# A change to a kernel

A Trainium2 kernel in raw Bass. Each change is traced through the code before it is run; then its result is given, and at the end why.

## The inputs

The reference program's inputs, by name, type and shape:

~~~text
L0_attn_x: float32 [16, 512, 256]
L0_attn_Wq: float32 [256, 256]
L0_attn_Wkv_short: float32 [256, 512]
L0_attn_Wkv_long: float32 [256, 512]
L0_attn_Wo: float32 [256, 256]
L0_attn_mix_weight: float32 []
L0_attn_decay_factor: float32 []
L0_ffn_wf: float32 [256, 256]
L0_ffn_uf: float32 [256, 256]
L0_ffn_bf: float32 [256]
L0_ffn_wi: float32 [256, 256]
L0_ffn_ui: float32 [256, 256]
L0_ffn_bi: float32 [256]
L0_ffn_wc: float32 [256, 256]
L0_ffn_uc: float32 [256, 256]
L0_ffn_bc: float32 [256]
L0_ffn_wo: float32 [256, 256]
L0_ffn_uo: float32 [256, 256]
L0_ffn_bo: float32 [256]
L0_ffn_in_c: float32 [256]
~~~

## The kernel

This version passes the check below. Parts that the changes do not touch are left out, as marked.

~~~python
import concourse.bass as bass
from concourse import mybir
from concourse.alu_op_type import AluOpType as ALU
from contextlib import ExitStack
F32 = mybir.dt.float32
F32R = mybir.dt.float32r
BF16 = mybir.dt.bfloat16
ACT = mybir.ActivationFunctionType
B, L, H = 16, 512, 256
P = 128
NH = 16
HD = H // NH
TC = L // P
KC = H // P
GH = 4
GATES = 3
UNITS = 2 * NH // GH
SLOTS = UNITS * TC
RING = 4
# ... lines 20 to 25 stand in the diff
BIAS_ROW = 3 * HD
NB = 2 * (TC - 1) + 1
MAX_ROW = BIAS_ROW + NB
ROWS = MAX_ROW + 2
HALF = P // 2
# ... lines 31 to 44 stand in the diff
    value = b * per + k
    if isinstance(value, int) and value <= 0:
        return
    eng.wait_ge(sem, value)
# ... lines 49 to 59 stand in the diff
        pb = lambda n, s: ctx.enter_context(nc.psum_tensor(n, s, F32))
# ... lines 61 to 69 stand in the diff
        vals = sb("vals", [P, TC, 2, 2, VHALF])
        maxes = sb("maxes", [P, 2, 2, GH // 2, TC])
        shift_rows = sb("shift_rows", [GH * TC, 2, P], F32R)
        pv_sb = sb("pv_sb", [P, 2, L])
        rden = sb("rden", [P, 2, TC, GH])
        o_att = [sb(f"o_att{a}", [P, TC, NH, HD]) for a in range(2)]
        o_sum = sb("o_sum", [P, TC, H])
        ot_h, ot_l = sb("ot_h", [P, KC, L], F32R), sb("ot_l", [P, KC, L], F32R)
        res = sb("res", [P, TC, H])
        stats, mv = sb("stats", [P, TC, 6]), sb("mv", [P, TC, 2])
# ... lines 80 to 88 left out
        stage = probs[:, :, :, :].rearrange("p a h n -> p (a h n)")
        st_q = stage[:, 0:512].rearrange("p (k n) -> p k n", k=KC)
        st_kv = [stage[:, 512 + 1024 * a:1536 + 1024 * a].rearrange("p (k n) -> p k n", k=KC) for a in range(2)]
        st_o = stage[:, 2560:3072].rearrange("p (k n) -> p k n", k=KC)
        rows_in = o_sum[:, :, :].rearrange("p t n -> p (t n)")
        rows_tmp = res[:, :, :].rearrange("p t n -> p (t n)")
        rows_out = ot_h[:, :, :].rearrange("p k n -> p (k n)")
        rows_h = ot_l[:, :, :].rearrange("p k n -> p (k n)")
# ... lines 97 to 114 stand in the diff
                   (w_hi[:, 1, :, :], w_lo[:, 1, :, :], st_kv[0][:, :, 0:H], 1.0),
                   (w_hi[:, 2, :, :], w_lo[:, 2, :, :], st_kv[1][:, :, 0:H], INV)]
        weights += [(wv_hi[:, k, :, a, :], wv_lo[:, k, :, a, :], st_kv[a][:, k, H:2 * H].rearrange("p (f n) -> p f n", f=2),
                     (LONG, SHORT)[a]) for a in range(2) for k in range(KC)]
        weights += [(w_hi[:, 3, :, :], w_lo[:, 3, :, :], st_o, 1.0)]
        block = ctx.enter_context(nc.Block())
        @block.sync
        def _(sp):
            copy_words = lambda dst, src: sp.dma_start(dst.bitcast(F32), src.bitcast(F32))
            for dst, src in ((st_q, Wq.rearrange("(k p) n -> p k n", p=P)), (st_kv[0], Wkl.rearrange("(k p) n -> p k n", p=P)),
# ... lines 125 to 128 left out
                sp.dma_start(dst, src).then_inc(const_in, 16)
            sp.wait_ge(rows_made, N_ROWS)
            for i in range(RING):
                for at in (0, HALF):
                    copy_words(q_op[i][at + BIAS_ROW:at + MAX_ROW, :, :],
                               rows_h[0:NB, 0:L].unsqueeze(1).to_broadcast([NB, GH // 2, L])).then_inc(rows_set, 16)
                    copy_words(k_op[i][at + BIAS_ROW:at + ROWS, :, :],
                               rows_out[0:NR, i % 2 * L:(i % 2 + 1) * L].unsqueeze(1).to_broadcast([NR, GH // 2, L])).then_inc(rows_set, 16)
            def load_rows(dst, h, part, half, pos, order, s):
                at = pos + HD * h
                for r, src in enumerate(order):
                    to = HALF * (h % 2) + HD * r
# ... lines 141 to 158 stand in the diff
                for s in range(SLOTS):
                    first = isinstance(b, int) and b == -1
                    if s % 4 == 0 and not (first and s == 20) or first and s == 18:
                        for h in range(GH):
                            load_k(*unit_of(b, (s + 3) // 4 + 3), h)
                    if s % 8 == 2:
# ... lines 165 to 182 stand in the diff
            for g in range(GATES):
                sp.dma_start(shared.stage_w[:, g, :, :], wx[g].rearrange("(k p) n -> p k n", p=P)).then_inc(shared.wx_in, 16)
            for g in range(GATES):
                sp.dma_start(shared.stage_u[:, g, :, :], uc[g].rearrange("(k p) n -> p k n", p=P)).then_inc(shared.uc_in, 16)
            sp.dma_start(shared.bias_in[:, :, :], gate_bias).then_inc(shared.params_in, 16)
            sp.dma_start(shared.c_in[:, :], in_c).then_inc(shared.params_in, 16)
            sp.dma_start(shared.bo_row[:, :], bo.unsqueeze(0).to_broadcast([P, H])).then_inc(shared.params_in, 16)
        @block.gpsimd
        def _(pool):
            for n, value in ((0, EPS), (1, -0.5), (2, -1.0)):
                pool.memset(consts[:, n, :], value).then_inc(ln_step, 1)
# ... lines 194 to 204 stand in the diff
                    pool.tensor_tensor(rstd[:, :], veps[:, :], consts[:, 1, :], ALU.pow).then_inc(ln_step, 1)
                    pool.tensor_tensor(nmr[:, :], mv[:, :, 0], consts[:, 2, :], ALU.mult).then_inc(ln_step, 1)
                    wait(pool, ln_step, bb, 4, 3 + 3)
                    pool.tensor_tensor(nmr[:, :], nmr[:, :], rstd[:, :], ALU.mult).then_inc(ln_step, 1)
# ... lines 209 to 215 stand in the diff
            for hi, _, value, factor in weights:
                act.activation(hi, value, ACT.Copy, scale=factor).then_inc(w_hi_done, 1)
            def exp_pair(b, s, hp):
                wait(act, b_full, b, 2 * SLOTS, 2 * s + hp + 1)
                wait(act, pv_full, b, SLOTS, s - 1)
# ... lines 221 to 249 stand in the diff
                    part_or_values(b, s)
                    if exists(b):
                        exp_pair(b, s, 1)
                    if 0 <= s - NORM_SLOT < TC and exists(b - 1):
                        t = s - NORM_SLOT
                        wait(act, ln_step, b - 1, 4, 3 + 4)
                        act.activation(res[:, t, :], res[:, t, :], ACT.Identity, bias=nmr[:, t:t + 1],
                                       scale=rstd[:, t:t + 1]).then_inc(normed, 1)
                        if t == TC - 1:
                            wait(act, normed, b - 1, TC, TC)
                            act.dma_start(x1[b - 1].rearrange("(t p) n -> p t n", p=P), res[:, :, :]).then_inc(x1_stored, 16)
                    if s % 4 == 0:
                        bb, u = (b, s // 4 - 1) if s else (b - 1, UNITS - 1)
                        if exists(bb):
                            wait(act, pv_full, bb, SLOTS, 4 * u + 4)
                            act.activation(pv_sb[:, u % 2, :], pv_ps[:, :], ACT.Copy).then_inc(pv_copied, 1)
            bodies(body)
        @block.vector
        def _(dve):
# ... lines 269 to 295 left out
            dve.memset(vals[:, :, :, :, :], 1.0).then_inc(ones_set, 1)
            dve.wait_ge(const_in, 12 * 16)
            dve.wait_ge(exp_mix, 1)
            shares_and_scales()
            def weights_rest(pieces):
                for n in pieces:
                    hi, lo, value, factor = weights[n]
                    dve.wait_ge(w_hi_done, n + 1)
                    dve.scalar_tensor_tensor(lo, value, factor, hi.bitcast(F32), ALU.mult, ALU.subtract).then_inc(w_lo_done, 1)
            weights_rest(range(3))
# ... lines 306 to 311 stand in the diff
                        rows_of_bias()
                    if isinstance(b, int) and b == -1 and s == 13:
                        weights_rest(range(3, len(weights)))
                        dve.tensor_scalar(tri_b[:, :, :, :], tri_sb[:, :, :, :], R, None, ALU.mult).then_inc(setup, 1)
                        dve.tensor_copy(eye_b[:, :], eye_sb[:, :]).then_inc(setup, 1)
                    if s == 22 and exists(b - 1):
                        wait(dve, bn_done, b - 1, TC, TC)
                    bb, u = unit_of(b, (s + AHEAD) // 4)
                    def reduce(hp, bb=bb, u=u, s=s):
                        if exists(bb):
                            wait(dve, a_full, bb, 8 * UNITS, 8 * u + 2 * (s % 4) + hp + 1)
# ... lines 323 to 362 stand in the diff
                            dve.bn_aggr(mv[:, t, :], stats[:, t, :]).then_inc(mv_done, 1)
            bodies(body)
# ... lines 365 to 375 stand in the diff
                for half in range(2):
                    yield pe.matmul(bank[:, P * chunk + HALF * half:P * chunk + HALF * half + HALF], tri_b[at:at + HALF, which, half, :],
                                    eye_b[at:at + HALF, :], start=False, stop=last and half == 1)
            def scores_of(b, s, hp):
                u, c = s // 4, s % 4
                q, k = q_op[u // 2], k_op[u % RING]
                banks = pairs_ps[pair_of(b, s, 2 * hp)]
                if c == 0 and hp == 0:
                    wait(pe, shift_loaded[u % 2], b, 16 * UNITS // 2, 16 * (u // 2 + 1))
                if exists(unit_of(b, (s + AHEAD) // 4)[0]):
                    wait(pe, a_reduced, b, 2 * SLOTS, 2 * (s + AHEAD - 1) + hp + 1)
                else:
                    wait(pe, a_reduced, B, 2 * SLOTS, 0)
                    wait(pe, exp_done, b, 2 * SLOTS, 2 * s - 2 + hp)
                rows = MAX_ROW + 1 + u % 2
                for j in range(2):
                    last = pe.matmul(banks[:, j, :], k[HALF * j:HALF * j + rows, hp, P * c:P * c + P], q[HALF * j:HALF * j + rows, hp, :],
                                     start=True, stop=u % 2 == 0)
                return last, banks
            def scores_for_max(b, s, hp):
# ... lines 396 to 406 left out
                if exists(b):
                    wait(pe, exp_done, b, 2 * SLOTS, 2 * s + hp)
                else:
                    wait(pe, a_reduced, b, 2 * SLOTS, 2 * (s + AHEAD) - 2 + hp)
                for j in range(2):
                    at = HALF * j
                    last = pe.matmul(banks[:, j, :], q[at:at + MAX_ROW, hp, P * c:P * c + P], k[at:at + MAX_ROW, hp, :],
                                     start=True, stop=u % 2 == 0)
                return last, banks
            def diagonals(banks, which, c):
                for pair in zip(*(diagonal(banks[:, j, :], which, j, c, True) for j in range(2))):
                    last = pair[1]
# ... lines 419 to 434 left out
            def weigh(b, s):
                u, c = s // 4, s % 4
                g, att = u // 2, u % 2
                wait(pe, exp_done, b, 2 * SLOTS, 2 * s + 2)
                if c == 0:
                    wait(pe, pv_copied, b, UNITS, u)
                    if u in (0, UNITS // 2):
                        wait(pe, done["v"], b, 8, 4 if u == 0 else 8)
                for h in range(GH):
                    at = VW * (GH * (g % 2) + h)
# ... lines 445 to 505 stand in the diff
                    if exists(bb):
                        weigh(bb, ss)
            bodies(body)
class Shared:
    def __init__(self, nc, ctx):
        sb = lambda n, s: ctx.enter_context(nc.sbuf_tensor(n, s, F32))
        sem = lambda n: ctx.enter_context(nc.semaphore(n))
        self.ident = sb("ident_sb", [P, P])
        self.x_step = sb("x_step", [P, TC, H])
        self.bias_in, self.c_in, self.bo_row = sb("bias_in", [P, GATES, KC]), sb("c_in", [P, KC]), sb("bo_row", [P, H])
        self.probs = sb("probs", [P, 2, GH, L])
# ... lines 517 to 520 left out
        self.x1_stored, self.x_in, self.output_in, self.wx_in, self.uc_in, self.params_in = map(
            sem, ("x1_stored", "x_step_in", "output_in", "wx_in", "uc_in", "params_in"))
def recurrence_phase(nc, shared, x1, out):
    T = B
    ctx = ExitStack()
    with ctx:
        sb = lambda n, s, d=F32: ctx.enter_context(nc.sbuf_tensor(n, s, d))
        pb = lambda n, s: ctx.enter_context(nc.psum_tensor(n, s, F32))
        sem = lambda n: ctx.enter_context(nc.semaphore(n))
# ... lines 530 to 533 left out
        x_step, id_sb, x_in, bias_in = shared.x_step, shared.ident, shared.x_in, shared.bias_in
        xt_h, xt_l = sb("xs_h", [P, KC, L], F32R), sb("xs_l", [P, KC, L], F32R)
# ... lines 536 to 540 left out
        stats, mv = sb("stats2", [P, BACK, TC, 6]), sb("mv2", [P, BACK, TC, 2])
# ... lines 542 to 544 left out
        work = [pb(f"work2_{i}", [P, L]) for i in range(2)]
        w_hi, w_lo, biased, state_set, state_hi_set, xs_full, xs_hi, xs_lo = map(sem, (
            "w2_hi_done", "w2_lo_done", "biased", "state_set", "state_hi_set", "xs_full", "xs_hi", "xs_lo"))
        hp_full, hp_done, gate_full, gate_done, kept, gained, s_done, s_hi, s_lo = map(sem, (
            "hp_full", "hp_done", "gate_full", "gate_done", "kept", "gained", "s_done", "s_hi_done", "s_lo_done"))
        co_full, co_done, pool_added, dve_added, tanh_done, sum_done, bn_done, mv_done, ln_step, normed = map(sem, (
            "co_full", "co_done", "pool_added", "dve_added", "tanh_done", "sum_done", "bn2_done", "mv2_done", "ln2_step", "normed2"))
        in_back = [sem(f"in_back{i}") for i in range(BACK)]
        stored = [sem(f"stored{i}") for i in range(BACK)]
# ... lines 554 to 565 left out
        def _(sp):
# ... lines 567 to 578 left out
        def _(pool):
# ... lines 580 to 606 left out
        def _(act):
            def weight_hi(n):
                loaded, loads, hi, _, value, factor = pieces[n]
                act.wait_ge(loaded, 16 * loads)
                act.activation(hi, value, ACT.Copy, scale=factor).then_inc(w_hi, 1)
            def gate(t, n):
                k, g = n // GATES, n % GATES
                act.wait_ge(gate_full, t * 6 + n + 1)
                act.activation(act_out[:, k, g, :], gate_ps[n][:, :], ACT.Tanh, bias=bias[:, g, k:k + 1],
                               scale=0.5 if g < 2 else 1.0).then_inc(gate_done, 1)
# ... lines 617 to 662 left out
            def normalise(r, i):
                t = r * BACK + i
                act.wait_ge(ln_step, t * 4 + 3 + 4)
                for c in range(TC):
                    act.activation(summed[:, i, c, :], summed[:, i, c, :], ACT.Identity, bias=nmr[:, i, c:c + 1],
                                   scale=rstd[:, i, c:c + 1]).then_inc(normed, 1)
# ... lines 669 to 677 left out
        def _(dve):
            def weight_lo(n):
                _, _, hi, lo, value, factor = pieces[n]
                dve.wait_ge(w_hi, n + 1)
                dve.scalar_tensor_tensor(lo, value, factor, hi.bitcast(F32), ALU.mult, ALU.subtract).then_inc(w_lo, 1)
            def step_lo(t, k):
                dve.wait_ge(xs_hi, t * 2 + k + 1)
                dve.tensor_tensor(xt_l[:, k, :], work[k][:, :], xt_h[:, k, :].bitcast(F32), ALU.subtract).then_inc(xs_lo, 1)
            def keep_hpre(t):
                dve.wait_ge(hp_full, t * 2 + 2)
                dve.tensor_copy(hpre[:, t, 2:4, :], work[1][:, :].rearrange("p (c n) -> p c n", c=2)).then_inc(hp_done, 1)
            def keep_state(t, k):
                dve.wait_ge(gate_done, t * 6 + 3 * k + 1)
                dve.scalar_tensor_tensor(keep[:, k, :], act_out[:, k, 0, :], 1.0, state[:, k, :], ALU.add, ALU.mult).then_inc(kept, 1)
            def add_gain(t, k):
                dve.wait_ge(gate_done, t * 6 + 3 * k + 3)
                dve.scalar_tensor_tensor(gain[:, k, :], act_out[:, k, 1, :], 1.0, act_out[:, k, 2, :], ALU.add, ALU.mult).then_inc(gained, 1)
                dve.wait_ge(kept, t * 2 + k + 1)
                dve.wait_ge(gained, t * 2 + k + 1)
                dve.scalar_tensor_tensor(state[:, k, :], keep[:, k, :], 0.5, gain[:, k, :], ALU.mult, ALU.add).then_inc(s_done, 1)
# ... lines 698 to 703 stand in the diff
            dve.tensor_copy(bias[:, 2, :], bias_in[:, 2, :]).then_inc(biased, 1)
            step_lo(0, 0)
            step_lo(0, 1)
            weight_lo(0)
            weight_lo(1)
            keep_hpre(0)
            dve.wait_ge(state_set, 1)
            for k in range(KC):
                dve.tensor_scalar(state[:, k, :], gain[:, 0, :], shared.c_in[:, k:k + 1], None, ALU.mult).then_inc(state_set, 1)
            dve.wait_ge(state_set, 1 + KC)
            dve.tensor_copy(s_h[:, :, :], state[:, :, :]).then_inc(state_hi_set, 1)
            dve.wait_ge(state_hi_set, 1)
            for k in range(KC):
                dve.tensor_tensor(s_l[:, k, :], state[:, k, :], s_h[:, k, :].bitcast(F32), ALU.subtract).then_inc(s_lo, 1)
# ... lines 718 to 737 left out
            for i in range(2):
                dve.wait_ge(co_full, i + 1)
                dve.tensor_tensor(c_out[:, 2 * i:2 * i + 2, :], work[i][:, :].rearrange("p (c n) -> p c n", c=2),
                                  shared.bo_row[:, :].unsqueeze(1).to_broadcast([P, 2, H]), ALU.add).then_inc(co_done, 1)
            dve.wait_ge(co_done, 2)
            dve.wait_ge(hp_done, 2 * T)
            def add_state(t):
                dve.tensor_tensor(hpre[:, t, 0, :], hpre[:, t, 0, :], c_out[:, 0, :], ALU.add).then_inc(dve_added, 1)
            def add_x(r, i, first):
# ... lines 747 to 751 left out
                dve.tensor_tensor(summed[:, i, :, :], x_back[:, i, :, :], hpre[:, t, :, :], ALU.add).then_inc(sum_done, 1)
            def round_of_steps(r, first, last):
                for i in range(BACK):
                    t = r * BACK + i
                    dve.wait_ge(sum_done, t + 1)
                    for c in range(TC):
                        dve.bn_stats(stats[:, i, c, :], summed[:, i, c, :]).then_inc(bn_done, 1)
# ... lines 759 to 775 left out
        def _(pe):
            parts = [(0, 0), (1, 0), (0, 1)]
            def transpose_step(t, first):
                pe.wait_ge(x_in, t * 16 + 16)
                for k in range(KC):
                    if not first:
                        pe.wait_ge(hp_done, t * 2)
                    for c in range(TC):
                        last = pe.transpose(work[k][:, P * c:P * c + P], x_step[:, c, P * k:P * k + P], id_sb[:, :])
                    last.then_inc(xs_full, 1)
            def tokens_by(i, lhs, w, done):
                for j in range(2):
                    c = 2 * i + j
                    terms = [(k, a, d) for k in range(KC) for a, d in parts]
                    for m, (k, a, d) in enumerate(terms):
                        last = pe.matmul(work[i][:, H * j:H * j + H], lhs[a][:, k, P * c:P * c + P], (wo_h, wo_l)[d][:, w, k, :],
                                         start=(m == 0), stop=(m == len(terms) - 1))
                last.then_inc(done, 1)
            def gates_of(n, k, lhs, rhs, start, stop):
                g, mc = n % GATES, n // GATES
                for m, (a, d) in enumerate(parts):
                    last = pe.matmul(gate_ps[n][:, :], lhs[a][:, g, k, P * mc:P * mc + P], rhs[d][:, k, :],
                                     start=start and m == 0, stop=stop and m == len(parts) - 1)
                return last
            def from_x(t, first):
                pe.wait_ge(xs_lo, t * 2 + 2)
                if first:
                    pe.wait_ge(w_lo, 1)
                for i in range(2):
                    tokens_by(i, (xt_h, xt_l), 0, hp_full)
                if first:
                    pe.wait_ge(w_lo, 2)
# ... lines 808 to 812 left out
            def from_state(t):
                for k in range(KC):
                    pe.wait_ge(s_lo, t * 2 + k + 1)
                    for n in range(GATES * KC):
                        last = gates_of(n, k, (uc_h, uc_l), (s_h, s_l), False, k == KC - 1)
                        if k == KC - 1:
                            last.then_inc(gate_full, 1)
# ... lines 820 to 822 left out
            pe.wait_ge(w_lo, 3)
            with pe.Fori(0, T - 2) as t:
                from_state(t)
                from_x(t + 1, False)
                transpose_step(t + 2, False)
            from_state(T - 2)
            from_x(T - 1, False)
            from_state(T - 1)
            pe.wait_ge(s_lo, 2 * T + 2)
            pe.wait_ge(hp_done, 2 * T)
# ... lines 833 to 844 stand in the diff
    import numpy as np
    pos = np.arange(L, dtype=np.float32)
    chunk = np.arange(L) // P
    rows = ROWS - BIAS_ROW
    q = np.zeros((NB, L), np.float32)
    k = np.zeros((rows, 2, L), np.float32)
    for n in range(1, TC):
        before, own = (chunk < n).astype(np.float32), (chunk == n).astype(np.float32)
# ... lines 853 to 856 left out
    kab = np.zeros((rows, 2), np.float32)
    kab[:NB, 0], kab[NB:, 1] = 1, 1
    later = -2 * np.maximum(np.arange(P)[None, :] - np.arange(P)[:, None], 0).astype(np.float32)
    both = np.stack([later.T, later]).reshape(2, 2, P // 2, P).transpose(2, 0, 1, 3)
    return {"ident": np.eye(P, dtype=np.float32), "tri": np.concatenate([both, both]),
            "eye": np.concatenate([np.eye(P // 2, dtype=np.float32)] * 2), "qrows": q, "krows": k.reshape(rows, 2 * L), "kab": kab}
def kernel(**inputs):
    import numpy as np
    import concourse.bacc as bacc
    from concourse.bass_utils import run_bass_kernel_spmd
    own = {k.removeprefix("L0_"): np.asarray(v) for k, v in inputs.items()}
# ... lines 868 to 874 stand in the diff
        "wo": t("ffn_wo"), "uo": t("ffn_uo"), "bo": own["ffn_bo"], "in_c": by_partition(own["ffn_in_c"]),
    } | constants()
    arrays = {f"in_{k}": np.ascontiguousarray(v) for k, v in arrays.items()}
    nc = bacc.Bacc("TRN2", target_bir_lowering=False, num_devices=1)
    args = [nc.dram_tensor(k, v.shape, mybir.dt.from_np(v.dtype), kind="ExternalInput").ap() for k, v in arrays.items()]
    out = nc.dram_tensor("out", (B, L, H), F32, kind="ExternalOutput").ap()
    build(nc, *args, out)
    result = run_bass_kernel_spmd(nc, [arrays], core_ids=[0])
    return result.results[0]["out"]
~~~

## The check

Each version is built for the chip and then run in the instruction-level simulator with its race detector on. The run must end, and the outputs must be finite and agree with the reference within bounds. A version can fail by a data race, a semaphore race, a deadlock, NaN or inf, wrong values, a read of memory that it has not written, or a refusal by the build. The simulator fills memory that was never written with NaN and refuses most reads of bytes that still belong to an earlier tile.

## Change 1, to the kernel above

~~~diff
--- before.py
+++ after.py
@@ -20,6 +20,7 @@
 AHEAD = 8
 SCALE = 0.25
 PAIRS = 3
+GAP = P // (GH * TC)
 LEAD = 3
 BACK = 4
 EPS = 1e-5
@@ -31,14 +32,14 @@
 TINY = 2.0 ** -20
 VW = HD + 1
 VHALF = 8 * VW + HD - 1
-TASKS = {0: ("v", 2, 0), 3: ("v", 3, 0), 4: ("ot", 0, -1), 7: ("ot", 1, -1), 8: ("xt", 0, 1), 11: ("xt", 1, 1),
-         12: ("kq", 0, 1), 15: ("kq", 1, 1), 16: ("kq", 2, 1), 19: ("wo", 0, -1), 20: ("wo", 1, -1),
-         23: ("v", 0, 1), 24: ("v", 1, 1), 27: ("kq", 3, 1), 28: ("kq", 4, 1), 31: ("kq", 5, 1),
-         2: ("pvt", UNITS - 1, -1)}
-TASKS |= {4 * u + 6: ("pvt", u, 0) for u in range(UNITS - 1)}
-TASKS |= {4 * u - 3: ("shift", u, 0) for u in range(1, UNITS)} | {SLOTS - 3: ("shift", 0, 1)}
+KQ_ORDER = [1, 0, 2, 4, 3, 5]
+TASKS = {0: ("ot", 0, -1), 2: ("v", (4,), 0), 3: ("v", (5,), 0), 4: ("v", (6,), 0), 6: ("ot", 1, -1), 7: ("v", (7,), 0),
+         8: ("wo", (0,), -1), 12: ("wo", (1,), -1), 16: ("wo", (2, 3), -1), 20: ("v", (0, 1), 1), 24: ("v", (2,), 1), 28: ("v", (3,), 1)}
+TASKS |= {10 + 4 * i + half: ("kq", (n, half), 1) for i, n in enumerate(KQ_ORDER) for half in range(2)}
+TASKS |= {4 * m + 1: ("turn", m, 0) for m in range(UNITS)}
+XT_SLOT, XT_LOAD_SLOT = 4, 10
 NORM_SLOT = 25
-COUNT = {"v": 4, "ot": 2, "wo": 2, "xt": 2, "kq": 6, "pvt": UNITS, "shift": UNITS}
+COUNT = {"v": 8, "ot": 2, "wo": 4, "kq": 6}
 def exists(b):
     return not isinstance(b, int) or 0 <= b < B
 def wait(eng, sem, b, per, k):
@@ -49,11 +50,20 @@
 def bodies(body):
     for b in range(-1, B + 1):
         body(b)
+def turned(b, m):
+    sums = (b, m - 1) if m else (b - 1, UNITS - 1)
+    maxima = unit_of(b, m + 1)
+    return sums if exists(sums[0]) else None, maxima if exists(maxima[0]) else None
+def has_task(b, s):
+    if s not in TASKS:
+        return False
+    kind, n, off = TASKS[s]
+    return any(turned(b, n)) if kind == "turn" else exists(b + off)
 def pair_of(b, s, i):
     return (4 * (b * SLOTS + s) + i) % PAIRS
 def unit_of(b, u):
     return (b, u) if u < UNITS else (b + 1, u - UNITS)
-def attention_phase(nc, shared, x, x1, Wq, Wks, Wkl, Wo, mix, decay, wx, uc, gate_bias, wo, uo, bo, in_c, ident, tri, eye, qrows, krows, kab):
+def attention_phase(nc, shared, x, xT, x1, Wq, Wks, Wkl, Wo, mix, decay, wx, uc, gate_bias, wo, uo, bo, in_c, ident, tri, eye, qrows, krows, kab):
     ctx = ExitStack()
     with ctx:
         sb = lambda n, s, d=F32: ctx.enter_context(nc.sbuf_tensor(n, s, d))
@@ -61,9 +71,10 @@
         sem = lambda n: ctx.enter_context(nc.semaphore(n))
         w_hi, w_lo = sb("w_hi", [P, 4, KC, H], F32R), sb("w_lo", [P, 4, KC, H], F32R)
         wv_hi, wv_lo = sb("wv_hi", [P, KC, 2, 2, P], F32R), sb("wv_lo", [P, KC, 2, 2, P], F32R)
-        x_in, probs, id_sb, x1_stored = shared.x_step, shared.probs, shared.ident, shared.x1_stored
+        probs, id_sb, x1_stored = shared.probs, shared.ident, shared.x1_stored
+        xt_in = shared.x_step[:, :, :].rearrange("p c n -> p (c n)").rearrange("p (k n) -> p k n", k=KC)
         x_res = sb("x_res", [P, TC, H])
-        xt_h, xt_l = sb("xt_h", [P, KC, L], F32R), sb("xt_l", [P, KC, L], F32R)
+        xt_h, xt_l = ([sb(f"xt_{n}{i}", [P, KC, L], F32R) for i in range(2)] for n in "hl")
         kq_h, kq_l = sb("kq_h", [P, 3, 2, L], F32R), sb("kq_l", [P, 3, 2, L], F32R)
         k_op = [sb(f"k_op{i}", [P, GH // 2, L], F32R) for i in range(RING)]
         q_op = [sb(f"q_op{i}", [P, GH // 2, L], F32R) for i in range(RING)]
@@ -97,18 +108,19 @@
         pairs_ps = [pb(f"pair_ps{i}", [P, 2, L]) for i in range(PAIRS)]
         pv_ps = pb("pv_ps", [P, L])
         work = pb("work", [P, L])
+        turned_maxima = work[0:GH * TC, :].rearrange("p (g e) -> p g e", e=32)[:, :, 32 - GAP:32]
         const_in, rows_set, setup, ones_set, exp_mix = map(sem, ("const_in", "rows_set", "setup", "ones_set", "exp_mix"))
         x_loaded, res_loaded = map(sem, ("x_loaded", "res_loaded"))
         k_loaded = [sem(f"k_loaded{i}") for i in range(RING)]
         q_loaded = [sem(f"q_loaded{i}") for i in range(RING)]
         shift_loaded = [sem(f"shift_loaded{i}") for i in range(2)]
-        full = {n: sem(f"{n}_full") for n in COUNT}
+        full = {n: sem(f"{n}_full") for n in (*COUNT, "turn")}
         b_full, a_full, pv_full = map(sem, ("b_full", "a_full", "pv_full"))
         a_reduced, exp_done, pv_copied = map(sem, ("a_reduced", "exp_done", "pv_copied"))
-        xt_hi, kq_hi, ot_hi = map(sem, ("xt_hi", "kq_hi", "ot_hi"))
+        xt_hi, xt_lo, kq_hi, ot_hi = map(sem, ("xt_hi", "xt_lo", "kq_hi", "ot_hi"))
         rden_done, osum_done, bn_done, mv_done = map(sem, ("rden_done", "osum_done", "bn_done", "mv_done"))
         ln_step, normed = map(sem, ("ln_step", "normed"))
-        done = {n: sem(f"{n}_done") for n in COUNT}
+        done = {n: sem(f"{n}_done") for n in (*COUNT, "pvt", "shift")}
         w_hi_done, w_lo_done, rows_made, scales = map(sem, ("w_hi_done", "w_lo_done", "rows_made", "scales"))
         N_ROWS, N_SCALES, N_SETUP = 4, 13, 2
         weights = [(w_hi[:, 0, :, :], w_lo[:, 0, :, :], st_q, 1.0),
@@ -141,18 +153,18 @@
                     copy_words(dst[to:to + HD, h // 2, :], src[at:at + HD, part, half, :]).then_inc(s, 16)
             def projected(b, n):
                 if isinstance(b, int):
-                    wait(sp, done["kq"], b, 6, n)
+                    wait(sp, done["kq"], b, 6, KQ_ORDER.index(n) + 1)
             def load_k(b, u, h):
                 if exists(b):
                     g, att = u // 2, u % 2
                     if h == 0:
-                        projected(b, 3 * (g // 2) + 2 * att + 1)
+                        projected(b, 3 * (g // 2) + 2 * att)
                         wait(sp, b_full, b, 2 * SLOTS, 8 * (u - RING + 1))
                     load_rows(k_op[u % RING], h, 2 * att, g // 2, 64 * (g % 2), (kq_h, kq_l, kq_h), k_loaded[u % RING])
             def load_q(b, g, h):
                 if exists(b):
                     if h == 0:
-                        projected(b, 3 * (g // 2) + 2)
+                        projected(b, 3 * (g // 2) + 1)
                         wait(sp, b_full, b, 2 * SLOTS, 2 * (8 * g - 14))
                     load_rows(q_op[g], h, 1, g // 2, 64 * (g % 2), (kq_h, kq_h, kq_l), q_loaded[g])
             def body(b):
@@ -165,18 +177,18 @@
                         bb, u = unit_of(b, (s + 14) // 4)
                         for h in range(GH):
                             load_q(bb, u // 2, h)
-                    if s in TASKS and TASKS[s][0] == "shift":
-                        _, u, off = TASKS[s]
-                        bb = b + off
-                        if exists(bb):
+                    if s in TASKS and TASKS[s][0] == "turn":
+                        _, maxima = turned(b, TASKS[s][1])
+                        if maxima:
+                            bb, u = maxima
                             wait(sp, done["shift"], bb, UNITS, u + 1)
                             row = MAX_ROW + u % 2
                             copy_words(q_op[u // 2][row:row + HALF + 1:HALF, :, :].rearrange("r h (t n) -> r (h t) n", n=P),
                                        shift_rows[:, u % 2, :]).then_inc(shift_loaded[u % 2], 16)
             bodies(body)
-            sp.wait_ge(full["xt"], 2 * B)
+            sp.wait_ge(xt_lo, B)
             sp.wait_ge(x1_stored, 16 + 16 * (B - 1))
-            sp.dma_start(x_in[:, :, :], x1[0].rearrange("(c p) n -> p c n", p=P)).then_inc(shared.x_in, 16)
+            sp.dma_start(shared.x_step[:, :, :], x1[0].rearrange("(c p) n -> p c n", p=P)).then_inc(shared.x_in, 16)
             sp.wait_ge(pv_full, B * SLOTS)
             for g, w in enumerate((wo, uo)):
                 sp.dma_start(shared.stage_o[:, g, :, :], w.rearrange("(k p) n -> p k n", p=P)).then_inc(shared.output_in, 16)
@@ -194,11 +206,20 @@
             pool.wait_ge(ln_step, 3)
             pool.memset(nmr[:, :], 0.0).then_inc(x1_stored, 16)
             def body(b):
+                def add_attentions(bb, n):
+                    wait(pool, done["pvt"], bb, UNITS, UNITS // 2 * (n + 1))
+                    o = [a[:, :, NH // 2 * n:NH // 2 * (n + 1), :].rearrange("p t h d -> p t (h d)") for a in o_att]
+                    pool.tensor_tensor(o_sum[:, :, P * n:P * n + P], o[0], o[1], ALU.add).then_inc(osum_done, 1)
                 bb = b - 1
                 if exists(bb):
-                    wait(pool, done["pvt"], bb, UNITS, UNITS)
-                    pool.tensor_tensor(o_sum[:, :, :], o_att[0][:, :, :, :].rearrange("p t h d -> p t (h d)"),
-                                       o_att[1][:, :, :, :].rearrange("p t h d -> p t (h d)"), ALU.add).then_inc(osum_done, 1)
+                    add_attentions(bb, 1)
+                if exists(b + 1):
+                    wait(pool, xt_hi, b + 1, 1, 1)
+                    pool.tensor_tensor(xt_l[(b + 1) % 2][:, :, :], xt_in, xt_h[(b + 1) % 2][:, :, :].bitcast(F32),
+                                       ALU.subtract).then_inc(xt_lo, 1)
+                if exists(b):
+                    add_attentions(b, 0)
+                if exists(bb):
                     wait(pool, mv_done, bb, TC, TC)
                     pool.tensor_tensor(veps[:, :], mv[:, :, 1], consts[:, 0, :], ALU.add).then_inc(ln_step, 1)
                     wait(pool, ln_step, bb, 4, 3 + 1)
@@ -209,7 +230,7 @@
             bodies(body)
         @block.scalar
         def _(act):
-            act.dma_start(x_in[:, :, :], x[0].rearrange("(t p) n -> p t n", p=P)).then_inc(x_loaded, 16)
+            act.dma_start(xt_in, xT[0].rearrange("(k p) n -> p k n", p=P)).then_inc(x_loaded, 16)
             act.wait_ge(const_in, 12 * 16)
             act.activation(EXPM, MIX, ACT.Exp, scale=-1.0).then_inc(exp_mix, 1)
             act.wait_ge(scales, N_SCALES)
@@ -221,29 +242,36 @@
                 act.activation(probs[:, s % 2, 2 * hp:2 * hp + 2, :], pairs_ps[pair_of(b, s, 2 * hp)][:, :, :], ACT.Exp,
                                scale=LAM if s // 4 % 2 else 1.0).then_inc(exp_done, 1)
             def part_or_values(b, s):
-                if s not in TASKS or not exists(b + TASKS[s][2]):
+                if not has_task(b, s):
                     return
                 kind, n, off = TASKS[s]
                 bb = b + off
-                if kind in ("xt", "kq", "ot"):
-                    dst, ready, scale = {"xt": (xt_h[:, n % 2, :], xt_hi, 1.0), "ot": (ot_h[:, n % 2, :], ot_hi, 1.0),
-                                         "kq": (kq_h[:, n % 3, n // 3, :], kq_hi, SCALE if n % 3 == 1 else 1.0)}[kind]
-                    wait(act, full[kind], bb, COUNT[kind], n + 1)
-                    act.activation(dst, work[:, :], ACT.Copy, scale=scale).then_inc(ready, 1)
+                if kind == "ot":
+                    wait(act, full["ot"], bb, 2, n + 1)
+                    act.activation(ot_h[:, n, :], work[:, :], ACT.Copy).then_inc(ot_hi, 1)
+                if kind == "kq" and n[1]:
+                    m = n[0]
+                    wait(act, full["kq"], bb, 6, KQ_ORDER.index(m) + 1)
+                    act.activation(kq_h[:, m % 3, m // 3, :], work[:, :], ACT.Copy, scale=SCALE if m % 3 == 1 else 1.0).then_inc(kq_hi, 1)
                 if kind == "v":
-                    wait(act, full["v"], bb, 4, n + 1)
-                    if n == 2:
+                    wait(act, full["v"], bb, 8, n[-1] + 1)
+                    if n[0] == 4:
                         wait(act, pv_full, bb, SLOTS, 0)
-                    for j in range(2):
-                        src = work[:, 256 * j:256 * j + 256].rearrange("p (a h d) -> p a h d", a=2, d=HD)
-                        dst = vals[:, 2 * (n % 2) + j, n // 2, :, 0:8 * VW].rearrange("p a (h e) -> p a h e", e=VW)[:, :, :, 0:HD]
+                    for m in n:
+                        src = work[:, H * (m % 2):H * (m % 2) + H].rearrange("p (a h d) -> p a h d", a=2, d=HD)
+                        dst = vals[:, m % 4, m // 4, :, 0:8 * VW].rearrange("p a (h e) -> p a h e", e=VW)[:, :, :, 0:HD]
                         act.activation(dst, src, ACT.Copy).then_inc(done["v"], 1)
             def body(b):
                 for s in range(SLOTS):
-                    if s == 1 and exists(b) and exists(b + 1):
-                        act.dma_start(x_in[:, :, :], x[b + 1].rearrange("(t p) n -> p t n", p=P)).then_inc(x_loaded, 16)
+                    if s == XT_SLOT and exists(b + 1):
+                        wait(act, x_loaded, b + 1, 16, 16)
+                        act.activation(xt_h[(b + 1) % 2][:, :, :], xt_in, ACT.Copy).then_inc(xt_hi, 1)
+                    if s == XT_LOAD_SLOT and exists(b + 1) and exists(b + 2):
+                        wait(act, xt_hi, b + 1, 1, 1)
+                        wait(act, xt_lo, b + 1, 1, 1)
+                        act.dma_start(xt_in, xT[b + 2].rearrange("(k p) n -> p k n", p=P)).then_inc(x_loaded, 16)
                     if s == 21 and exists(b):
-                        wait(act, done["wo"], b, 2, 0)
+                        wait(act, done["wo"], b, 4, 0)
                         act.dma_start(x_res[:, :, :], x[b].rearrange("(t p) n -> p t n", p=P)).then_inc(res_loaded, 16)
                     if exists(b):
                         exp_pair(b, s, 0)
@@ -306,6 +334,36 @@
             def rest(dst, hi, sem_hi, kind, bb, n, scale):
                 wait(dve, sem_hi, bb, COUNT[kind], n + 1)
                 dve.scalar_tensor_tensor(dst, work[:, :], scale, hi.bitcast(F32), ALU.mult, ALU.subtract).then_inc(done[kind], 1)
+            def turn(b, m):
+                sums, maxima = turned(b, m)
+                wait(dve, full["turn"], b, UNITS, m + 2)
+                if maxima:
+                    bb, u = maxima
+                    wait(dve, shift_loaded[u % 2], bb, 16 * UNITS // 2, 16 * (u // 2))
+                    dve.tensor_scalar(shift_rows[:, u % 2, :].rearrange("p (g e) -> p g e", e=GAP), turned_maxima, -1.0, None,
+                                      ALU.mult).then_inc(done["shift"], 1)
+                if sums:
+                    bb, u = sums
+                    g, att = u // 2, u % 2
+                    o = work[:, :].rearrange("p (t h e) -> p t h e", t=TC, h=GH)
+                    dve.reciprocal(rden[:, att, :, :], o[:, :, :, HD]).then_inc(rden_done, 1)
+                    wait(dve, rden_done, bb, UNITS, u + 1)
+                    if u < 2:
+                        wait(dve, osum_done, bb, 2, 0)
+                    dve.tensor_tensor(o_att[att][:, :, GH * g:GH * g + GH, :], o[:, :, :, 0:HD],
+                                      rden[:, att, :, :].unsqueeze(3).to_broadcast([P, TC, GH, HD]),
+                                      ALU.mult).then_inc(done["pvt"], 1)
+            def add_rows(bb, *chunks):
+                first, past = chunks[0], chunks[-1] + 1
+                wait(dve, full["wo"], bb, 4, past)
+                wait(dve, res_loaded, bb, 16, 16)
+                wait(dve, x1_stored, bb, 16, 16)
+                at = H * (first % 2)
+                dve.tensor_tensor(res[:, first:past, :], work[:, at:at + H * len(chunks)].rearrange("p (t n) -> p t n", n=H),
+                                  x_res[:, first:past, :], ALU.add).then_inc(done["wo"], len(chunks))
+                wait(dve, done["wo"], bb, 4, past)
+                for t in chunks:
+                    dve.bn_stats(stats[:, t, :], res[:, t, :]).then_inc(bn_done, 1)
             def body(b):
                 for s in range(SLOTS):
                     if isinstance(b, int) and b == -1 and s == 12:
@@ -323,40 +381,18 @@
                             dve.reduce_max(maxes[:, u % 2, :, hp, s % 4], pairs_ps[pair_of(b, s, 2 * hp + 1)][:, :, :],
                                            mybir.AxisListType.X).then_inc(a_reduced, 1)
                     reduce(0)
-                    if s in TASKS and exists(b + TASKS[s][2]):
+                    if has_task(b, s):
                         kind, n, off = TASKS[s]
-                        bb = b + off
-                        if kind == "xt":
-                            rest(xt_l[:, n, :], xt_h[:, n, :], xt_hi, kind, bb, n, 1.0)
-                        if kind == "kq":
-                            rest(kq_l[:, n % 3, n // 3, :], kq_h[:, n % 3, n // 3, :], kq_hi, kind, bb, n, SCALE if n % 3 == 1 else 1.0)
+                        if kind == "kq" and n[1]:
+                            m = n[0]
+                            rest(kq_l[:, m % 3, m // 3, :], kq_h[:, m % 3, m // 3, :], kq_hi, kind, b + off, KQ_ORDER.index(m),
+                                 SCALE if m % 3 == 1 else 1.0)
                         if kind == "ot":
-                            rest(ot_l[:, n, :], ot_h[:, n, :], ot_hi, kind, bb, n, 1.0)
-                        if kind == "shift":
-                            wait(dve, full["shift"], bb, UNITS, n + 1)
-                            wait(dve, shift_loaded[n % 2], bb, 16 * UNITS // 2, 16 * (n // 2))
-                            dve.tensor_scalar(shift_rows[:, n % 2, :], work[0:GH * TC, 0:P], -1.0, None, ALU.mult).then_inc(done["shift"], 1)
-                        if kind == "pvt":
-                            g, att = n // 2, n % 2
-                            o = work[:, :].rearrange("p (t h e) -> p t h e", t=TC, h=GH)
-                            wait(dve, full["pvt"], bb, UNITS, n + 1)
-                            dve.reciprocal(rden[:, att, :, :], o[:, :, :, HD]).then_inc(rden_done, 1)
-                            wait(dve, rden_done, bb, UNITS, n + 1)
-                            if n < 2:
-                                wait(dve, osum_done, bb, 1, 0)
-                            dve.tensor_tensor(o_att[att][:, :, GH * g:GH * g + GH, :], o[:, :, :, 0:HD],
-                                              rden[:, att, :, :].unsqueeze(3).to_broadcast([P, TC, GH, HD]),
-                                              ALU.mult).then_inc(done["pvt"], 1)
+                            rest(ot_l[:, n, :], ot_h[:, n, :], ot_hi, kind, b + off, n, 1.0)
+                        if kind == "turn":
+                            turn(b, n)
                         if kind == "wo":
-                            wait(dve, full["wo"], bb, 2, n + 1)
-                            wait(dve, res_loaded, bb, 16, 16)
-                            wait(dve, x1_stored, bb, 16, 16)
-                            r = res[:, 2 * n:2 * n + 2, :]
-                            dve.tensor_tensor(r, work[:, :].rearrange("p (t n) -> p t n", t=2), x_res[:, 2 * n:2 * n + 2, :],
-                                              ALU.add).then_inc(done["wo"], 1)
-                            wait(dve, done["wo"], bb, 2, n + 1)
-                            for j in range(2):
-                                dve.bn_stats(stats[:, 2 * n + j, :], res[:, 2 * n + j, :]).then_inc(bn_done, 1)
+                            add_rows(b + off, *n)
                     reduce(1)
                     if s == 22 and exists(b - 1):
                         for t in range(TC):
@@ -365,11 +401,11 @@
         @block.tensor
         def _(pe):
             pe.wait_ge(const_in, 12 * 16)
-            def three(out, lhs, rhs):
+            def three(out, lhs, rhs, ks=range(KC)):
                 last = None
-                pairs = [(k, a, c) for k in range(KC) for a, c in ((0, 0), (1, 0), (0, 1))]
-                for i, (k, a, c) in enumerate(pairs):
-                    last = pe.matmul(out, lhs(a, k), rhs(c, k), start=(i == 0), stop=(i == len(pairs) - 1))
+                for k in ks:
+                    for a, c in ((0, 0), (1, 0), (0, 1)):
+                        last = pe.matmul(out, lhs(a, k), rhs(c, k), start=(k == 0 and a + c == 0), stop=(k == KC - 1 and c == 1))
                 return last
             def diagonal(bank, which, h, chunk, last):
                 at = HALF * (h % 2)
@@ -445,61 +481,69 @@
                     last = pe.matmul(pv_ps[32 * h:32 * h + 32, :], vals[:, c, g // 2, att, at:at + 32], probs[:, s % 2, h, :],
                                      start=(c == 0), stop=(c == TC - 1))
                 last.then_inc(pv_full, 1)
+            def work_free(b, s):
+                for back in range(1, SLOTS + 1):
+                    at, ob = (s - back, b) if s >= back else (s - back + SLOTS, b - 1)
+                    if has_task(ob, at):
+                        kind, n, off = TASKS[at]
+                        if kind == "turn":
+                            sums, maxima = turned(ob, n)
+                            if sums:
+                                wait(pe, done["pvt"], sums[0], UNITS, sums[1] + 1)
+                            if maxima:
+                                wait(pe, done["shift"], maxima[0], UNITS, maxima[1] + 1)
+                        elif kind == "kq":
+                            if n[1]:
+                                wait(pe, done["kq"], ob + off, 6, KQ_ORDER.index(n[0]) + 1)
+                        else:
+                            wait(pe, done[kind], ob + off, COUNT[kind], (n if kind == "ot" else n[-1]) + 1)
+                        break
             def work_task(b, s):
                 kind, n, off = TASKS[s]
                 bb = b + off
-                if not exists(bb):
-                    return
-                for back in range(1, SLOTS + 1):
-                    at, ob = (s - back, b) if s >= back else (s - back + SLOTS, b - 1)
-                    if isinstance(ob, int) and ob < -1:
-                        break
-                    if at in TASKS and exists(ob + TASKS[at][2]):
-                        k0, n0, off0 = TASKS[at]
-                        per, m = (8, 2 * n0 + 2) if k0 == "v" else (COUNT[k0], n0 + 1)
-                        wait(pe, done[k0], ob + off0, per, m)
-                        break
-                if kind == "xt":
-                    wait(pe, x_loaded, bb, 16, 16)
-                    for t in range(TC):
-                        last = pe.transpose(work[:, P * t:P * t + P], x_in[:, t, P * n:P * n + P], id_sb[:, :])
+                work_free(b, s)
+                if kind in ("kq", "v"):
+                    wait(pe, xt_lo, bb, 1, 1)
+                    xt = (xt_h[bb % 2], xt_l[bb % 2])
+                    if bb == 0:
+                        pe.wait_ge(w_lo_done, 3 if kind == "kq" else len(weights))
                 if kind == "kq":
-                    w, half = (1, 0, 2)[n % 3], n // 3
-                    if isinstance(bb, int) and bb == 0 and n == 0:
-                        pe.wait_ge(w_lo_done, 3)
-                    wait(pe, done["xt"], bb, 2, 2)
-                    last = three(work[:, :], lambda a, k: (w_hi, w_lo)[a][:, w, k, P * half:P * half + P],
-                                 lambda a, k: (xt_h, xt_l)[a][:, k, :])
+                    m, half = n
+                    w, cols = (1, 0, 2)[m % 3], m // 3
+                    last = three(work[:, :], lambda a, k: (w_hi, w_lo)[a][:, w, k, P * cols:P * cols + P],
+                                 lambda a, k: xt[a][:, k, :], (half,))
+                    if half:
+                        last.then_inc(full["kq"], 1)
                 if kind == "v":
-                    wait(pe, done["xt"], bb, 2, 2)
-                    if isinstance(bb, int) and bb == 0 and n == 0:
-                        pe.wait_ge(w_lo_done, len(weights))
-                    for j in range(2):
-                        t = 2 * (n % 2) + j
-                        last = three(work[:, 256 * j:256 * j + 256], lambda a, k: (xt_h, xt_l)[a][:, k, P * t:P * t + P],
-                                     lambda a, k: (wv_hi, wv_lo)[a][:, k, n // 2, :, :])
+                    for m in n:
+                        t, at = m % 4, H * (m % 2)
+                        three(work[:, at:at + H], lambda a, k: xt[a][:, k, P * t:P * t + P],
+                              lambda a, k: (wv_hi, wv_lo)[a][:, k, m // 4, :, :]).then_inc(full["v"], 1)
                 if kind == "ot":
-                    wait(pe, osum_done, bb, 1, 1)
+                    wait(pe, osum_done, bb, 2, n + 1)
                     for t in range(TC):
                         last = pe.transpose(work[:, P * t:P * t + P], o_sum[:, t, P * n:P * n + P], id_sb[:, :])
+                    last.then_inc(full["ot"], 1)
                 if kind == "wo":
                     wait(pe, done["ot"], bb, 2, 2)
-                    for j in range(2):
-                        t = 2 * n + j
-                        last = three(work[:, 256 * j:256 * j + 256], lambda a, k: (ot_h, ot_l)[a][:, k, P * t:P * t + P],
-                                     lambda a, k: (w_hi, w_lo)[a][:, 3, k, :])
-                if kind == "pvt":
-                    wait(pe, pv_copied, bb, UNITS, n + 1)
-                    for t in range(TC):
-                        last = pe.transpose(work[:, P * t:P * t + P], pv_sb[:, n % 2, P * t:P * t + P], id_sb[:, :])
-                if kind == "shift":
-                    wait(pe, a_reduced, bb, 8 * UNITS, 8 * n + 8)
-                    last = pe.transpose(work[0:GH * TC, 0:P], maxes[:, n % 2, :, :, :].rearrange("p a h t -> p (a h t)"), id_sb[:, :])
-                last.then_inc(full[kind], 1)
+                    for t in n:
+                        at = H * (t % 2)
+                        three(work[:, at:at + H], lambda a, k: (ot_h, ot_l)[a][:, k, P * t:P * t + P],
+                              lambda a, k: (w_hi, w_lo)[a][:, 3, k, :]).then_inc(full["wo"], 1)
+                if kind == "turn":
+                    sums, maxima = turned(b, n)
+                    if sums:
+                        wait(pe, pv_copied, sums[0], UNITS, sums[1] + 1)
+                        for t in range(TC):
+                            last = pe.transpose(work[:, P * t:P * t + P], pv_sb[:, sums[1] % 2, P * t:P * t + P], id_sb[:, :])
+                    if maxima:
+                        wait(pe, a_reduced, maxima[0], 8 * UNITS, 8 * maxima[1] + 8)
+                        last = pe.transpose(turned_maxima, maxes[:, maxima[1] % 2, :, :, :].rearrange("p a h t -> p (a h t)"), id_sb[:, :])
+                    last.then_inc(full["turn"], 1)
             def body(b):
                 for s in range(SLOTS):
                     scores(b, s, 0)
-                    if s in TASKS:
+                    if has_task(b, s):
                         work_task(b, s)
                     scores(b, s, 1)
                     bb, ss = (b, s - 1) if s else (b - 1, SLOTS - 1)
@@ -698,6 +742,7 @@
             def state_lo(t, k):
                 dve.wait_ge(s_hi, t * 2 + k + 1)
                 dve.tensor_tensor(s_l[:, k, :], state[:, k, :], s_h[:, k, :].bitcast(F32), ALU.subtract).then_inc(s_lo, 1)
+            dve.wait_ge(shared.x1_stored, 16 + 16 * B)
             dve.wait_ge(shared.params_in, 3 * 16)
             dve.memset(gain[:, 0, :], 2.0).then_inc(state_set, 1)
             dve.tensor_scalar(bias[:, 0:2, :], bias_in[:, 0:2, :], 0.5, None, ALU.mult).then_inc(biased, 1)
@@ -833,12 +878,12 @@
             pe.wait_ge(w_lo, 4)
             for i in range(2):
                 tokens_by(i, (s_h, s_l), 1, co_full)
-def build(nc, x, Wq, Wkv_short, Wkv_long, Wo, mix, decay, wx, uc, gate_bias, wo, uo, bo, in_c,
+def build(nc, x, xT, Wq, Wkv_short, Wkv_long, Wo, mix, decay, wx, uc, gate_bias, wo, uo, bo, in_c,
           ident, tri, eye, qrows, krows, kab, out):
     x1 = nc.dram_tensor("x1_dram", [B, L, H], F32, kind="Internal").ap()
     with ExitStack() as ctx:
         shared = Shared(nc, ctx)
-        attention_phase(nc, shared, x, x1, Wq, Wkv_short, Wkv_long, Wo, mix, decay, wx, uc, gate_bias, wo, uo, bo, in_c,
+        attention_phase(nc, shared, x, xT, x1, Wq, Wkv_short, Wkv_long, Wo, mix, decay, wx, uc, gate_bias, wo, uo, bo, in_c,
                         ident, tri, eye, qrows, krows, kab)
         recurrence_phase(nc, shared, x1, out)
 def constants():
@@ -868,7 +913,7 @@
     by_partition = lambda a: np.moveaxis(a.reshape(*a.shape[:-1], KC, P), -1, 0)
     t = lambda n: np.ascontiguousarray(own[n].T)
     arrays = {
-        "x": own["attn_x"], "Wq": own["attn_Wq"], "Wkv_short": own["attn_Wkv_short"], "Wkv_long": own["attn_Wkv_long"],
+        "x": own["attn_x"], "xT": np.moveaxis(own["attn_x"], 1, 2), "Wq": own["attn_Wq"], "Wkv_short": own["attn_Wkv_short"], "Wkv_long": own["attn_Wkv_long"],
         "Wo": own["attn_Wo"], "mix": own["attn_mix_weight"].reshape(1), "decay": own["attn_decay_factor"].reshape(1),
         "wx": np.stack([t("ffn_wf"), t("ffn_wi"), t("ffn_wc")]), "uc": np.stack([t("ffn_uf"), t("ffn_ui"), t("ffn_uc")]),
         "gate_bias": by_partition(np.stack([own["ffn_bf"], own["ffn_bi"], own["ffn_bc"]])),
~~~

### Trace

1. Hunks in order.
 - `GAP` = 128 // 16 = 8.
 - `TASKS`, `KQ_ORDER` and `COUNT` are rewritten, and `turned` and `has_task` are new.
 - `xT` becomes an input, `xt_in` is a view of `x_step`, and `xt_h`/`xt_l` become two buffers each (+8 KiB).
 - `turned_maxima` is a view of bank `work`, and the semaphores `xt_lo` and `turn_full` are new.
 - SP: indices in `projected`, the turn branch, and the tail wait.
 - Pool: `add_attentions` in halves, and `xt_l` made there.
 - ACT: `xt_h` copy at slot 4, reload at slot 10, and v in single pieces.
 - DVE: `turn` and `add_rows`.
 - PE: `three` with `ks`, `work_free`, and the tasks.
 - Recurrence: one DVE wait on `x1_stored`.
 - Host: `xT`.

2. Slot table. ot 0, 6; v 2, 3, 4, 7, 20, 24, 28; wo 8, 12, 16; kq 10/11, 14/15, 18/19, 22/23, 26/27, 30/31; turn 1, 5, ..., 29. No key is overwritten. Each kq pair occupies adjacent slots, so no other task touches `work` between its halves.

3. Accumulation across the kq halves. Half 0 gives `start=(k == 0 and a + c == 0)` once. Half 1 never starts, and stops at k=1, c=1. The PSUM page says a `first_mm` clears the bits of the whole bank, but no other matmul targets `work` between slots 10 and 11. At half 1, `work_free` finds half 0, skips its `n[1]` test and breaks; PE order is enough. The sum closes.

4. Does `turn` mix data in one bank? The pv transposes fill 128t + 32h + e. `work[0:16]` is viewed as [16, 16, 32] and cut to e = 24..31, giving [16, 16, 8], 128 columns for the [128, 16] input. DVE reads e = 0..15 and e = 16 (`HD`) for the sums, so the overwritten e >= 24 are never used as sums. The maxima transpose is issued after the pv transposes, and PE matmuls complete in order. The fp32 output is strided, which the PSUM page calls slow, not wrong; its warning about paired slots concerns 1- and 2-byte elements. `shift_rows` viewed with e=8 is also [16, 16, 8]. The layout agrees.

5. `turn` counts. At b=-1 only m=7 has a unit, (0, 0). DVE waits -8 + 9 = 1. At b=0, m=0 it waits 2, while sums are None and maxima are (0, 1). At b=B, m=0 it waits 8B + 2; PE has issued 1 + 8B + 1. Matches. A tuple (0, 0) is truthy, so `any` holds.

6. Can PE overwrite `work` early? After a turn, `work_free` waits for `done["pvt"]` at u+1 and `done["shift"]` at u+1, each when present. After v it waits for n[-1]+1, after wo likewise, after kq index+1. `add_rows` with (2, 3) increments by 2, reaching 4b+4. Reads of the bank by ACT and DVE in kq and ot are sequenced by `kq_hi`/`ot_hi`. No collision remains.

7. Deadlock around pv. At slot 4m+1 PE waits for `pv_copied` of unit m-1. ACT copies it at the end of slot 4m after `pv_full` 4u+4, which PE issued in `weigh(b, 4m-1)` at the end of slot 4m. ACT's `exp_pair` there needs only scores of slot 4m and, by `pv_full`, `weigh(b, 4m-2)`, which PE issued at the end of slot 4m-1. No cycle. For maxima, unit m+1 is reduced in slots 4m-4..4m-1, ahead of 4m+1.

8. Pool's order in body b: `add_attentions(b-1, 1)` needs pvt 8 (slot 1), `xt_l` needs slot 4, `add_attentions(b, 0)` needs pvt 4 (unit 3, turn m=4, slot 17), and `mv_done` of b-1 comes at slot 22. Monotone. Users: ot 0 of b-1 at slot 0 needs `osum_done` 2(b-1)+1, from slot 17 of the previous body; ot 1 at slot 6 needs 2(b-1)+2; ACT at slot 10 needs `xt_lo` b+2. DVE at u < 2 waits for 2b, which Pool meets after slot 1. At b=B there is no xt work. No stall is permanent.

9. Overwriting `o_sum`. Half 0 of b is written after pvt(b, 3), whose `full["turn"]` follows PE's slot-0 transpose of b-1. Half 1 is written after slot 1 of b+1, past slot 6 of b. Ordered.

10. The xt buffers. `xt_h[(b+1) % 2]` last served b-1, whose final reader is v 7 at slot 7 of body b-1. ACT waited for that `full["v"]` at 8 before slot 4 of b, and Pool follows by `xt_hi`. `x_step` is reloaded only after `xt_hi` and `xt_lo`, both b+2. PE reads after `xt_lo`, which follows `xt_hi`. SP's tail waits for `xt_lo` = B before loading x1 there.

11. kq readiness and reuse. Part 0 is m%3==0 (k, att 0), part 1 is q, part 2 is k att 1; `projected` uses 3*(g//2)+2*att and +1, and waits index+1. First batch: q g=0 at slot 18 needs m=1 (slot 11), k u=0 needs m=0 (slot 15), u=1 at slot 24 needs m=2 (slot 19). Reuse: m=5 is rewritten at slot 31 while u=7 was loaded at slot 16 and is first scored for maxima at slot 20; m=3 at 27 against u=6 loaded at 12; m=4 at 23 against q g=3 loaded at 10, scored at 16; m=2 at 19 against u=3 loaded at 0. The `k_loaded` waits lie in left-out lines, so that ordering rests on them.

12. v pieces. Half 0 for b+1 starts at slot 20; the last weigh with half 0 of b is slot 15, issued in slot 16. Half 1 waits `pv_full` 32b. The readers wait for 4 and 8, matching COUNT 8. `w_lo_done` is waited for on batch 0, and DVE makes the rest at s=13, before slot 20.

13. wo columns: t=1 uses 256..511 on both sides, and (2, 3) uses offset 0. `stats` count is 4 before slot 22. `x_res` reload waits 4b.

14. New operands. Pool subtracts two SBUF tensors into F32R with no PSUM, which is permitted by its memory rules; the Trainium skill does not say anything specific about F32R output there. `xT` is [B, 256, 512], giving [128, 2, 512], the shape of `xt_in`; host order matches `build`.

15. Space. The visible attention tiles come to about 139 KiB and shared ones about 22 KiB; the rest is left out. PSUM stays 8 banks.

16. Recurrence overlay. The last x1 DMA may still read `res`. DVE now waits for 16 + 16B, which equals the memset's 16 plus B stores. ACT and PE reach state and projections only through DVE's `xs_lo`, later than this wait. Early ACT weight writes sit in tiles whose placement is left out.

17. Weighing. No count, order or layout broke. The riskiest access is the maxima transpose into columns shared with pv; `work_free`'s double wait and `32 - GAP:32` close it. Residual doubt lies in the strided transpose output, Pool's F32R write and the overlay. A pass is forecast.

Verdict before the run: it passes the check (chance of passing: 84 in 100).

### Result

The version passed the check. It also gave the right result on a Trainium2 chip.

## Why change 1 passed

A near version read memory that it had not written, or went out of bounds:

~~~text
RuntimeError: Attempt to read data for sbuf tensor res (id: 41) accessed memory that's potentially conflicting with
  - bias (line 571, 
~~~

From that version to this one:

~~~diff
--- before.py
+++ after.py
@@ -743,4 +743,5 @@
                 dve.wait_ge(s_hi, t * 2 + k + 1)
                 dve.tensor_tensor(s_l[:, k, :], state[:, k, :], s_h[:, k, :].bitcast(F32), ALU.subtract).then_inc(s_lo, 1)
+            dve.wait_ge(shared.x1_stored, 16 + 16 * B)
             dve.wait_ge(shared.params_in, 3 * 16)
             dve.memset(gain[:, 0, :], 2.0).then_inc(state_set, 1)
~~~

The weakest place is the hand-over between the phases. `x1_stored` gets 16 from Pool's memset of `nmr` and 16 from each batch's ACT store of `res`, so 16 + 16 * B means that the last store has finished reading `res`. The line `dve.wait_ge(shared.x1_stored, 16 + 16 * B)` holds DVE until then, ahead of its `memset(gain[:, 0, :], 2.0)` and its writes of `bias`.

The near version lacks only that line. Its message says that a read of `res` met memory potentially conflicting with `bias`, a tile of the recurrence. The two tiles likely share bytes. DVE's other waits there do not cover the store: `shared.params_in` is raised by SP after `pv_full`, while `res` of the last batch is normalised and stored later. The rule, from the message, is that a tile may not be written over another whose last reader is unfinished; the message does not say which read of `res` it caught, and the last one is the DMA issued by `act.dma_start(x1[b - 1]...`.

Inside the attention phase the riskiest sharing is that of `work` by sums and maxima. There `32 - GAP:32` keeps the maxima in columns 24 to 31 of each 32, past the sums at 0 to 16, and `work_free` waits for both readers.

The trace in hindsight. Step 16 decided it: it named the last x1 store's read of `res` and the sum 16 + 16B, though the closing step ranked the `work` sharing as riskier. Step 10 is right in "`xt_lo`, both b+2": the read of `xt_in` for batch b+1 is closed by `wait(act, xt_lo, b + 1, 1, 1)`, which is (b+1)·1 + 1 = b+2, so that count holds. Step 1 is false in one word: it calls `KQ_ORDER` rewritten, while the diff adds it as a new list, which changes no count; Steps 11, 15 and 16 rest partly on left-out lines: the `k_loaded` waits, the rest of the tiles and the placement of the early ACT weights. The result settles the strided transpose into `work`, Pool's F32R output and the overlay for this build, on the chip too.

To carry over. When a phase's tiles are freed and a next phase's tiles may take their bytes, find the last reader of each freed tile, and where that is a store DMA issued by ACT or SP, check that the next phase's first writer waits, directly or through another engine's wait, for its full count.
